# A change to a kernel

A Trainium2 kernel in raw Bass. Each change is traced through the code before it is run; then its result is given, and at the end why.

## The inputs

From the reference program:

~~~python
kernel_name = 'mk_adaln_d1_jaxref_r8_2db6c0'
_drawn_inputs = setup_inputs
def setup_inputs(seed: int=0):
    np.random.seed(seed)
    _w = jnp.asarray
    def _L0_attn_setup():
        import jax, jax.numpy as jnp
        import numpy as np
        BH = 32
        BW = 32
        key = jax.random.key(seed)
        k1, k2, k3, k4 = jax.random.split(key, 4)
        B, S, K, N = (2, 256, 512, 512)
        data = jax.random.normal(k1, (B, S, K), dtype=jnp.float32)
        weight = jax.random.normal(k2, (N, K), dtype=jnp.float32) * 0.02
        bias = jax.random.normal(k3, (N,), dtype=jnp.float32) * 0.02
        Nb, Kb = (N // BH, K // BW)
        block_on = jax.random.uniform(k4, (Nb, Kb)) < 0.3
        mask = jnp.repeat(jnp.repeat(block_on, BH, axis=0), BW, axis=1).astype(jnp.int32)
        return {'data': data, 'mask': mask, 'weight': weight, 'bias': bias}
    _L0_attn_in = _L0_attn_setup()
    def _L0_ffn_setup():
        import jax, jax.numpy as jnp
        import numpy as np
        DIM = 512
        HID = 1376
        R = 16
        SCALING = 32.0 / 16.0
        def _lora_linear(x, w, a, b):
            base = jnp.einsum('bsd,od->bso', x, w)
            low = jnp.einsum('bsr,or->bso', jnp.einsum('bsd,rd->bsr', x, a), b)
            return base + low * SCALING
        key = jax.random.key(seed)
        ks = jax.random.split(key, 10)
        s_in = 1.0 / np.sqrt(DIM)
        s_hid = 1.0 / np.sqrt(HID)
        return {'x': jax.random.normal(ks[0], (4, 256, DIM), jnp.float32), 'w1': jax.random.normal(ks[1], (HID, DIM), jnp.float32) * s_in, 'w3': jax.random.normal(ks[2], (HID, DIM), jnp.float32) * s_in, 'w2': jax.random.normal(ks[3], (DIM, HID), jnp.float32) * s_hid, 'lora_A1': jax.random.normal(ks[4], (R, DIM), jnp.float32) * s_in, 'lora_B1': jax.random.normal(ks[5], (HID, R), jnp.float32) * 0.02, 'lora_A3': jax.random.normal(ks[6], (R, DIM), jnp.float32) * s_in, 'lora_B3': jax.random.normal(ks[7], (HID, R), jnp.float32) * 0.02, 'lora_A2': jax.random.normal(ks[8], (R, HID), jnp.float32) * s_hid, 'lora_B2': jax.random.normal(ks[9], (DIM, R), jnp.float32) * 0.02}
    _L0_ffn_in = _L0_ffn_setup()
    _L0_c = _w((lambda *s: np.random.randn(*s).astype(np.float32) * 0.05)(2, 512))
    _L0_wmod = _w((lambda *s: np.random.randn(*s).astype(np.float32) * 0.05)(512, 6 * 512) * 512 ** (-0.5))
    _d = {'L0_attn_data': _L0_attn_in['data'], 'L0_attn_mask': _L0_attn_in['mask'], 'L0_attn_weight': _L0_attn_in['weight'], 'L0_attn_bias': _L0_attn_in['bias'], 'L0_ffn_w1': _L0_ffn_in['w1'], 'L0_ffn_w3': _L0_ffn_in['w3'], 'L0_ffn_w2': _L0_ffn_in['w2'], 'L0_ffn_lora_A1': _L0_ffn_in['lora_A1'], 'L0_ffn_lora_B1': _L0_ffn_in['lora_B1'], 'L0_ffn_lora_A3': _L0_ffn_in['lora_A3'], 'L0_ffn_lora_B3': _L0_ffn_in['lora_B3'], 'L0_ffn_lora_A2': _L0_ffn_in['lora_A2'], 'L0_ffn_lora_B2': _L0_ffn_in['lora_B2'], 'L0_c': _L0_c, 'L0_wmod': _L0_wmod}
    _x0 = _d['L0_attn_data']
    _d['L0_attn_data'] = jax.random.normal(jax.random.fold_in(jax.random.key(seed), 1), (2, 512, 512), dtype=_x0.dtype)
    del _x0
    return _d
def setup_inputs(seed=0):
    import zlib
    import numpy as np
    out = dict(_drawn_inputs(seed))
    spreads = {}
    factors = {'L0_attn_bias': 8.0}
    for name, (base, spread) in spreads.items():
        noise = np.random.default_rng([zlib.crc32(name.encode()), seed]).standard_normal(out[name].shape)
        drawn = base * np.exp(spread * noise) if base else spread * noise
        out[name] = jnp.asarray(drawn.astype(out[name].dtype))
    for name, factor in factors.items():
        out[name] = (out[name] * factor).astype(out[name].dtype)
    return out
~~~

## The kernel

This version passes the check below. Parts that the changes do not touch are left out, as marked.

~~~python
from contextlib import ExitStack
import numpy as np
import concourse.bass as bass
from concourse import mybir
P = 128
ALU = mybir.AluOpType
ACT = mybir.ActivationFunctionType
AX = mybir.AxisListType
F32 = mybir.dt.float32
F32R = mybir.dt.float32r
I32 = mybir.dt.int32
B, S, D, HID, R = 2, 512, 512, 1376, 16
# ... lines 13 to 16 left out
KT = D // P
T = S // P
TILES = B * T
NORMS = 2 * TILES
HT = -(-HID // P)
WIDTH = [min(P, HID - j * P) for j in range(HT)]
NB = D // BLOCK
HALF = D // 2
SLOTS = 4
WARM_MATMULS = 12
RANKS = 4 * R
QUAD = 32
SHIFT_A, SCALE_A, GATE_A, SHIFT_F, SCALE_F, GATE_F = range(6)
A2_COLS = -(-HT // 2) * P
LORA_B2, LORA_B13 = 0, 2 * D
LORA_A13 = LORA_B13 + HID
# ... lines 33 to 40 stand in the diff
SELECT, UV_SELECT = 0, KT
KEEP_B = UV_SELECT + 2 * QUAD
KEEP_A, KEEP_UV, HALF_ON = KEEP_B + 1, KEEP_B + 2, KEEP_B + 3
CONST_COLS = HALF_ON + 2
ORDER = (2, 3, 0, 1)
NORM_A, NORM_F = (0, 2), (1, 3)
X1_POOL = (0, 1)
# ... lines 48 to 59 stand in the diff
            jobs.append(("turn", STEP_TURN[s]))
    return jobs
SIDE_JOBS = side_jobs()
SIDE = {job: n for n, job in enumerate(SIDE_JOBS)}
def build(nc, x, x_cols, mask, weight, bias, ffn, lora, c, wmod_ca, wmod_sa, wmod, identity, blocks, consts, out):
    x_rows = x.rearrange("(b p t) d -> b p t d", b=B, p=P)
    out_rows = out.rearrange("b (p t) d -> b p t d", p=P)
    wmod_rows = wmod.rearrange("(k p) n -> p k n", p=P)
    with ExitStack() as ctx:
        def sb(name, shape, dt=F32, at=ctx):
            return at.enter_context(nc.sbuf_tensor(name, shape, dt))
        def sem(name):
            return ctx.enter_context(nc.semaphore(name))
        xt = sb("xt", [P, B, T, D])
        ht_hi = [sb(f"ht_hi{b}", [P, KT, S], F32R) for b in range(B)]
        ht_lo = [sb(f"ht_lo{b}", [P, KT, S], F32R) for b in range(B)]
        work = sb("work", [P, T, D])
        raw = sb("raw", [P, SLOTS, D])
# ... lines 78 to 80 left out
        gate_row = sb("gate_row", [P, D])
        gates_f = sb("gates_f", [P, P])
        parts = sb("parts", [P, LORA_COLS], F32R)
        b13 = sb("b13", [P, 2, P], F32R)
        shift = sb("shift", [P, KT, B])
        one_plus = sb("one_plus", [P, KT, B])
        stats = sb("stats", [P, 4, 2, 6])
# ... lines 88 to 93 stand in the diff
                up_hi.append(sb(f"w13_hi{j}", [P, KT, 2, WIDTH[j]], F32R, at))
                up_lo.append(sb(f"w13_lo{j}", [P, KT, 2, WIDTH[j]], F32R, at))
                down_hi.append(sb(f"w2_hi{j}", [P, D], F32R, at))
                down_lo.append(sb(f"w2_lo{j}", [P, D], F32R, at))
        up_hi, up_lo, down_hi, down_lo = [], [], [], []
        weight_tiles(range(1), ctx)
        with ExitStack() as early:
            wa_hi, wa_lo = [None] * B, [None] * B
            for b in (1, 0):
                wa_hi[b] = sb(f"wa_hi{b}", [P, KT, D], F32R, early)
# ... lines 104 to 110 stand in the diff
            wa = sb("wa", [P, KT, D], at=early)
            mask_sb = sb("mask_sb", [P, KT, D], I32, at=early)
            mask_part = sb("mask_part", [P, KT * NB], at=early)
            block_on = sb("block_on", [P, KT * NB], at=early)
            ct = sb("ct", [P, KT, B], at=early)
            silu_c = sb("silu_c", [P, KT, QUAD], at=early)
            uv_cols = sb("uv_cols", [P, KT, QUAD], at=early)
            norm_cols = sb("norm_cols", [P, T, QUAD + ROWS], F32R, early)
            mod_rows = sb("mod_rows", [P, HALF], at=early)
            gates_a = sb("gates_a", [P, P], at=early)
            block_ones = sb("block_ones", [P, P], at=early)
            hbuf = sb("hbuf", [P, 2, S], at=early)
            const = sb("const", [P, CONST_COLS], at=early)
            lora_raw = sb("lora_raw", [P, LORA_RAW], at=early)
# ... lines 125 to 130 stand in the diff
        up_a = ctx.enter_context(nc.psum_tensor("up_a", [P, S], F32))
        up_b = ctx.enter_context(nc.psum_tensor("up_b", [P, S], F32))
        side = [ctx.enter_context(nc.psum_tensor(f"side{n}", [P, 512], F32)) for n in range(2)]
        attn = [[side[0], side[1], acc[0], acc[1]], [acc[2], acc[3], acc[0], acc[1]]]
        c_loaded = sem("c_loaded")
        blocks_loaded = sem("blocks_loaded")
        const_loaded = sem("const_loaded")
# ... lines 138 to 148 left out
        lora_loaded = [sem(f"lora_loaded{n}") for n in range(len(LORA_CUTS))]
# ... lines 150 to 156 left out
        half_on_ready = sem("half_on_ready")
        parts_high_ready = sem("parts_high_ready")
        parts_ready = sem("parts_ready")
# ... lines 160 to 167 left out
        ca_out = sem("ca_out")
# ... lines 169 to 193 left out
        gate_spread = sem("gate_spread")
        gate_copied = sem("gate_copied")
        gate_row_loaded = [[sem(f"gate_row_loaded{n}_{b}") for b in range(B)] for n in range(2)]
        stats_ready = [sem(f"stats_ready{i}") for i in range(4)]
        moments_ready = [sem(f"moments_ready{i}") for i in range(4)]
# ... lines 199 to 204 stand in the diff
        h_by_dve = sem("h_by_dve")
        high_ready = sem("high_ready")
        low_by_pool = sem("low_by_pool")
        low_by_dve = sem("low_by_dve")
        attn_out = sem("attn_out")
# ... lines 210 to 213 left out
        merge_out = sem("merge_out")
        merged = sem("merged")
        w_high_ready = sem("w_high_ready")
        w_ready = sem("w_ready")
# ... lines 218 to 227 left out
        stored = sem("stored")
        def f32(ap):
            return ap.bitcast(F32)
        def x_chunk(b, k):
            return (work, raw)[b][:, k]
# ... lines 233 to 239 stand in the diff
                return src, up_hi[j][:, half], up_lo[j][:, half]
            return raw[0:WIDTH[j], r % SLOTS], down_hi[j][0:WIDTH[j]], down_lo[j][0:WIDTH[j]]
        def lora_place(n):
            start = sum(hi - lo for lo, hi in LORA_CUTS[n // LORA_EARLY * LORA_EARLY:n])
            return lora_raw[:, start:start + LORA_CUTS[n][1] - LORA_CUTS[n][0]]
        def turn_bank(q):
            return (up_a, up_b, side[0], side[1])[q]
        def merge_bank(r):
            return (up_b, up_a)[r] if r < FIRST_MERGES else side[SIDE[("merge", r)] % 2]
        def h_done(q):
            by_dve = sum(n in WHOLE_DVE for n in range(q + 1))
            return (h_by_dve, by_dve) if q in WHOLE_DVE else (h_by_act, q + 1 - by_dve)
        def x1_done(i):
            by_pool = sum(m in X1_POOL for m in range(i + 1))
            return (x1_by_pool, by_pool) if i in X1_POOL else (x1_by_dve, i + 1 - by_pool)
        def x2_done(n):
            by_pool = sum(m in X2_POOL for m in range(n + 1))
# ... lines 257 to 259 left out
        def moments_bank(b):
            return side[SIDE[("moments", 1)] % 2] if b else up_b
# ... lines 262 to 270 left out
        def _(sp):
            def load_x(b):
                for t in range(T):
                    sp.dma_start(xt[:, b, t], x_rows[b, :, t]).then_inc(x_loaded[b][t], 16)
            def load_x_chunk(b, k):
                sp.dma_start(x_chunk(b, k), x_cols[b, :, k]).then_inc(xc_loaded[b][k], 16)
            def load_lora(n):
                lo, hi = LORA_CUTS[n]
                if n == LORA_EARLY:
                    sp.wait_ge(parts_ready, LORA_EARLY)
                sp.dma_start(lora_place(n), lora[:, lo:hi]).then_inc(lora_loaded[n], 16)
            def load_mod(lo, hi, loaded):
                sp.dma_start(wmod_sb[:, :, (lo - GATE_A) * D:(hi - GATE_A) * D], wmod_rows[:, :, lo * D:hi * D]
                             ).then_inc(loaded, 16)
            for k in range(KT):
                sp.dma_start(mask_sb[:, k], mask[:, k]).then_inc(mask_loaded[k], 16)
                if k < 2:
                    at = slice(1, KT) if k else slice(0, 1)
                    sp.dma_start(ca_sb[:, at], wmod_ca[:, at]).then_inc(ca_loaded[k], 16)
                sp.dma_start(wa[:, k], weight[:, k]).then_inc(wa_loaded[k], 16)
# ... lines 291 to 293 left out
            sp.dma_start(sa_sb[:], wmod_sa).then_inc(sa_loaded, 16)
            for k in range(1, KT):
                load_x_chunk(1, k)
            load_mod(GATE_A, SHIFT_F, wmod_ga_loaded)
            load_lora(0)
            load_lora(1)
            load_x(1)
# ... lines 301 to 308 stand in the diff
                    for n in range(LORA_EARLY, len(LORA_CUTS)):
                        load_lora(n)
                if r >= SLOTS:
                    sp.wait_ge(w_ready, r - SLOTS + 1)
                else:
                    sp.wait_ge(x_low_ready[1], r + 1)
                sp.dma_start(raw[:, r % SLOTS], ffn[r]).then_inc(raw_loaded[r % SLOTS], 16)
            for b in range(B):
                sp.wait_ge(*((down_gated, T) if b else (gates_ready, 2)))
                load_gates(sp, 1, b)
            for n in range(TILES):
                sp.wait_ge(*x2_done(n))
                sp.dma_start(out_rows[n // T, :, n % T], xt[:, n // T, n % T]).then_inc(stored, 16)
            sp.wait_ge(stored, 16 * TILES)
        @block.gpsimd
        def _(pool):
# ... lines 325 to 328 left out
            for n, power in enumerate((-0.5, 0.5)):
                nc.gpsimd.memset(exponent[:, n], power).then_inc(exponent_ready, 1)
            def root(i, at, deviation=False):
                n, count = at.stop, at.stop - at.start
                pool.wait_ge(moments_ready[i], n)
                nc.gpsimd.tensor_scalar(rstd[:, i, at], moments[:, i, at, 1], EPS, None, ALU.add
                                        ).then_inc(variance_ready[i], count)
                pool.wait_ge(variance_ready[i], n)
                if deviation:
                    nc.gpsimd.tensor_tensor(moments[:, i, at, 1], rstd[:, i, at], exponent[:, 1, 0:count], ALU.pow
                                            ).then_inc(deviation_ready, 1)
                    pool.wait_ge(deviation_ready, NORM_A.index(i) + 1)
                nc.gpsimd.tensor_tensor(rstd[:, i, at], rstd[:, i, at], exponent[:, 0, 0:count], ALU.pow
                                        ).then_inc(rstd_ready[i], count)
# ... lines 343 to 346 left out
            def low(t):
                pool.wait_ge(high_ready, KT + t + 1)
                src = work[:, t].rearrange("p (k s) -> p k s", k=KT)
                tile = (slice(None), slice(None), slice(t * P, (t + 1) * P))
                nc.gpsimd.tensor_tensor(ht_lo[1][tile], src, f32(ht_hi[1][tile]), ALU.subtract
# ... lines 352 to 361 stand in the diff
                                            half_on[:, n:n + 1], None, ALU.mult).then_inc(b13_ready, 1)
            def add_x1(i):
                pool.wait_ge(attn_gated, i + 1)
                t = ORDER[i]
                nc.gpsimd.tensor_tensor(xt[:, 0, t], mid[t], xt[:, 0, t], ALU.add).then_inc(x1_by_pool, 1)
            def add_x2(n):
                b, t = divmod(n, T)
                pool.wait_ge(down_gated, n + 1)
                nc.gpsimd.tensor_tensor(xt[:, b, t], work[:, t], xt[:, b, t], ALU.add).then_inc(x2_by_pool, 1)
# ... lines 371 to 378 left out
            root(NORM_F[0], slice(0, 2))
            root(NORM_F[0], slice(2, T))
# ... lines 381 to 385 left out
            root(NORM_F[1], slice(0, 2))
            spread(5)
            root(NORM_F[1], slice(2, T))
# ... lines 389 to 401 left out
        def _(act):
# ... lines 403 to 405 left out
            act.dma_start(const[:], consts).then_inc(const_loaded, 16)
            act.wait_ge(bias_cleared, 1)
            for b in range(B):
                act.dma_start(bias_sb[2 * b + 1:2 * b + 2], bias).then_inc(bias_loaded, 16)
# ... lines 410 to 412 left out
            def ca_evacuate(n):
                act.wait_ge(ca_out, n + 1)
                if n:
                    act.wait_ge(ca_cols_out, 1)
                rows = P if n else QUAD
                nc.scalar.activation(mod_rows[0:rows, 0:P], up_b[0:rows, 0:P], ACT.Copy).then_inc(ca_rows_ready, 1)
# ... lines 419 to 429 left out
            def masked_weight_high(b, k):
                act.wait_ge(wa_masked, k + 1)
                act.wait_ge(ca_ready, 2 if k else 1)
                nc.scalar.activation(wa_hi[b][:, k], wa[:, k], ACT.Identity, scale=scale_col(b, k)
# ... lines 434 to 441 left out
            def gate_abs(n):
                act.wait_ge(gate_out, n + 1)
                act.wait_ge(*((cols_out, 1) if n else (sa_cols_out, 1)))
                nc.scalar.activation(mod_rows[:, 0:P], gate_bank(n)[:, 0:P], ACT.Abs, scale=2.0
                                     ).then_inc(gate_abs_ready, 1)
            def high(q):
# ... lines 448 to 450 left out
                nc.scalar.activation(ht_hi[0][:, q], turn_bank(q)[:], ACT.Identity, bias=shift[:, q, 0:1],
                                     scale=one_plus[:, q, 0:1]).then_inc(high_ready, 1)
            def whole(q):
                act.wait_ge(high_ready, q + 1)
                act.wait_ge(low_by_dve, q - 1)
                nc.scalar.activation(hbuf[:, q % 2], turn_bank(q)[:], ACT.Identity, bias=shift[:, q, 0:1],
                                     scale=one_plus[:, q, 0:1]).then_inc(h_by_act, 1)
            def modulate_tile(t):
# ... lines 459 to 461 left out
                for k in range(KT):
                    last = nc.scalar.activation(
                        work[:, t, k * P:(k + 1) * P], src[:, k * P:(k + 1) * P], ACT.Identity,
                        bias=shift[:, k, 1:2], scale=one_plus[:, k, 1:2])
                last.then_inc(h_by_act, 1)
                act.wait_ge(*h_done(KT + t))
# ... lines 468 to 473 stand in the diff
                nc.scalar.activation(dst, src, ACT.Copy).then_inc(w_high_ready, 1)
            def lora_high(n):
                lo, hi = LORA_CUTS[n]
                act.wait_ge(lora_loaded[n], 16)
                nc.scalar.activation(parts[:, lo:hi], lora_place(n), ACT.Copy).then_inc(parts_high_ready, 1)
# ... lines 479 to 490 left out
            masked_weight_high(1, 2)
            masked_weight_high(1, 3)
            x_high(1, 0)
            sa_evacuate()
            x_high(1, 1)
# ... lines 496 to 519 stand in the diff
                act.wait_ge(h1_out, s + 1)
                if s:
# ... lines 522 to 536 stand in the diff
        def _(dve):
            nc.vector.memset(f32(g_hi[0][:]), 1.0).then_inc(warm_ready, 1)
            def moment(i, n, src):
                if n >= 2:
                    dve.wait_ge(moments_ready[i], n - 1)
                nc.vector.bn_stats(stats[:, i, n % 2], src).then_inc(stats_ready[i], 1)
                dve.wait_ge(stats_ready[i], n + 1)
                nc.vector.bn_aggr(moments[:, i, n], stats[:, i, n % 2]).then_inc(moments_ready[i], 1)
            def moment_a(b, t):
                dve.wait_ge(x_loaded[b][t], 16)
                moment(NORM_A[b], t, xt[:, b, t])
            def norm(b, n, t):
                i = NORM_F[b]
# ... lines 550 to 555 stand in the diff
                cols = norm_cols[:, :, b * QUAD:b * QUAD + ROWS].rearrange("p t (v c) -> p t v c", v=2)
                nc.vector.tensor_copy(cols[:, :, :, 0:2], moments[:, NORM_A[b]].unsqueeze(3).broadcast_to([P, T, 2, 2])
                                      ).then_inc(norm_high_ready, 1)
                dve.wait_ge(norm_high_ready, b + 1)
                nc.vector.tensor_tensor(cols[:, :, :, 2], moments[:, NORM_A[b]], f32(cols[:, :, :, 0]), ALU.subtract
                                        ).then_inc(norm_cols_ready, 1)
# ... lines 562 to 566 left out
            def whole(q):
                dve.wait_ge(high_ready, q + 1)
                nc.vector.tensor_scalar(hbuf[:, q % 2], turn_bank(q)[:], one_plus[:, q, 0:1], shift[:, q, 0:1],
                                        ALU.mult, ALU.add).then_inc(h_by_dve, 1)
# ... lines 571 to 597 left out
            def mask_weight(k):
# ... lines 599 to 605 left out
                nc.vector.tensor_tensor(tile, tile, block_on[:, blocks].unsqueeze(2).broadcast_to([P, NB, BLOCK]),
                                        ALU.mult).then_inc(wa_masked, 1)
            def masked_weight_low(b, k):
                dve.wait_ge(wa_high_ready[b], k + 1)
                nc.vector.scalar_tensor_tensor(wa_lo[b][:, k], wa[:, k], scale_col(b, k), f32(wa_hi[b][:, k]),
                                               ALU.mult, ALU.subtract).then_inc(wa_low_ready[b], 1)
            def uv_sum():
                dve.wait_ge(uv_out, 1)
                dve.wait_ge(bias_loaded, 16 * B)
                nc.vector.tensor_tensor(uv_rows[:], up_a[:], bias_sb[:], ALU.add).then_inc(uv_rows_ready, 1)
            def uv_split():
                dve.wait_ge(uv_high_ready, 1)
                dve.wait_ge(const_loaded, 16)
                nc.vector.scalar_tensor_tensor(uv_parts[:], f32(uv_parts[:]), const[0:2 * QUAD, KEEP_UV:KEEP_UV + 1],
                                               up_a[0:2 * QUAD], ALU.mult, ALU.add).then_inc(uv_ready, 1)
            def gates_of(n):
# ... lines 622 to 624 left out
                                        ).then_inc(gate_sign_ready, 1)
                dve.wait_ge(gate_sign_ready, n + 1)
                nc.vector.scalar_tensor_tensor(dst[:], mod_rows[:, 0:P], 2 * GATE_MIN, dst[:], ALU.max, ALU.mult
                                               ).then_inc(gates_ready, 1)
            def lora_part(n):
                lo, hi = LORA_CUTS[n]
                keep = KEEP_A if n in LORA_A else KEEP_B
                dve.wait_ge(parts_high_ready, n + 1)
                nc.vector.scalar_tensor_tensor(parts[:, lo:hi], f32(parts[:, lo:hi]), const[:, keep:keep + 1],
                                               lora_place(n), ALU.mult, ALU.add).then_inc(parts_ready, 1)
            def attn_gate(b, i):
                t = ORDER[i]
                dve.wait_ge(attn_out, b * T + i + 1)
                dve.wait_ge(rstd_ready[NORM_A[b]], T)
                if b:
                    dve.wait_ge(gate_row_loaded[0][b], 16 * KT)
# ... lines 641 to 643 left out
                nc.vector.scalar_tensor_tensor(mid[b * T + t], attn[b][t][:], rstd[:, NORM_A[b], t:t + 1], gate_row_a[b],
                                               ALU.mult, ALU.mult).then_inc(attn_gated, 1)
            def add_x1(b, i):
                t = ORDER[i]
                dve.wait_ge(attn_gated, b * T + i + 1)
# ... lines 649 to 656 stand in the diff
                nc.vector.scalar_tensor_tensor(w, merge_bank(r)[0:rows, 0:cols], SCALING, w,
                                               ALU.mult, ALU.add).then_inc(merged, 1)
            def weight_low(r):
                src, high, low_part = weight_parts(r)
                dve.wait_ge(w_high_ready, r + 1)
                nc.vector.tensor_tensor(low_part, src, f32(high), ALU.subtract).then_inc(w_ready, 1)
            def down_end(n):
                b, t = divmod(n, T)
# ... lines 665 to 668 left out
                nc.vector.tensor_tensor(work[:, t], acc[t][:], gate_row[:], ALU.mult).then_inc(down_gated, 1)
# ... lines 670 to 672 left out
                nc.vector.tensor_tensor(xt[:, b, t], work[:, t], xt[:, b, t], ALU.add).then_inc(x2_by_dve, 1)
# ... lines 674 to 692 left out
            for t in range(T):
                moment_a(0, t)
            masked_weight_low(1, 1)
            norm_parts(0)
            columns_sa()
            masked_weight_low(1, 2)
# ... lines 699 to 748 stand in the diff
                        attn_gate(1, i)
# ... lines 750 to 762 stand in the diff
                        add_x1(1, i)
                elif s in (2, 3):
                    for t in (2 * s - 4, 2 * s - 3):
                        dve.wait_ge(x1_by_dve, T - len(X1_POOL) + ORDER.index(t) + 1)
                        moment(NORM_F[1], t, xt[:, 1, t])
                if s in (3, 4):
                    for t in (2 * s - 6, 2 * s - 5):
                        norm(1, t, t)
                if s == HT:
# ... lines 772 to 776 left out
        def _(pe):
            def free_side(job):
# ... lines 779 to 781 left out
                else:
                    kind, index = SIDE_JOBS[n - 2]
                    if kind == "moments":
                        pe.wait_ge(norm_rows_ready, 2)
                    elif kind == "gate":
                        pe.wait_ge(gates_ready, 2)
                    elif kind == "turn":
                        pe.wait_ge(*h_done(KT + index))
                    else:
# ... lines 791 to 797 stand in the diff
                    pe.wait_ge(attn_gated, T)
                dst = turn_bank(q)
                for t in range(T):
                    last = nc.tensor.transpose(dst[:, t * P:(t + 1) * P], work[:, t, q * P:(q + 1) * P], ident[:])
# ... lines 802 to 808 stand in the diff
            def rows_ca(n):
                pe.wait_ge(ca_loaded[n], 16)
                for k in range(KT):
                    for q in range(1, KT) if n else (0,):
                        last = nc.tensor.matmul(up_b[q * QUAD:(q + 1) * QUAD, 0:P], silu_c[:, k], ca_sb[:, q, k],
                                                start=(k == 0), stop=(k == KT - 1))
                last.then_inc(ca_out, 1)
            def columns_ca(n):
                pe.wait_ge(ca_rows_ready, n + 1)
                rows = P if n else QUAD
                nc.tensor.transpose(up_b[:, (n + 1) * P:(n + 1) * P + rows], mod_rows[0:rows, 0:P],
                                    ident[0:rows, 0:rows]).then_inc(ca_cols_out, 1)
# ... lines 821 to 839 left out
            def uv_select():
                pe.wait_ge(uv_rows_ready, 1)
                pe.wait_ge(const_loaded, 16)
                nc.tensor.matmul(up_a[0:2 * QUAD], const[:, UV_SELECT:UV_SELECT + 2 * QUAD], uv_rows[:],
                                 start=True, stop=True).then_inc(uv_selected, 1)
            def turn_moments(b):
# ... lines 846 to 848 left out
                dst = free_side(("moments", 1)) if b else up_b
# ... lines 850 to 853 left out
            def mod_rows_f():
                pe.wait_ge(wmod_f_loaded, 16)
                pe.wait_ge(gate_copied, 1)
                for k in range(KT):
                    for q in range(4):
                        at = ((SHIFT_F, SCALE_F)[q // 2] - GATE_A) * D + q % 2 * HALF
# ... lines 860 to 867 left out
            def gate_rows(n):
                at = ((GATE_F if n else GATE_A) - GATE_A) * D
# ... lines 870 to 881 left out
            def spread_gate():
                pe.wait_ge(gates_ready, 1)
                pe.wait_ge(norm_rows_ready, 1)
                for q in range(KT):
                    last = nc.tensor.matmul(up_b[:, q * P:(q + 1) * P],
                                            const[:, SELECT + q:SELECT + q + 1].broadcast_to([P, P]),
# ... lines 888 to 896 left out
            def attend(b, k, m, tiles):
# ... lines 898 to 905 left out
                for t in tiles:
                    if b and k == 0 and m == 0 and t in ORDER[0:2]:
                        pe.wait_ge(attn_gated, ORDER.index(t) + 1)
                    nc.tensor.matmul(attn[b][t][:], h[b][:, k, t * P:(t + 1) * P], w[b][:, k],
                                     start=(k == 0 and m == 0), stop=False)
            def attend_end(b):
                pe.wait_ge(norm_rows_ready, b + 1)
                pe.wait_ge(uv_ready, 1)
                rows = slice(b * QUAD, b * QUAD + ROWS)
                for t in ORDER:
# ... lines 916 to 922 stand in the diff
                elif r == 1:
                    pe.wait_ge(uv_ready, 1)
                else:
                    free_side(("merge", r))
                dst = merge_bank(r)
                if n < 2:
                    pe.wait_ge(b13_ready, 2 * (j + 1))
                    for k in range(KT // 2):
                        at = LORA_A13 + (n * KT // 2 + k) * P
# ... lines 932 to 949 stand in the diff
                        nc.tensor.matmul(dst[0:w], w_part[j][:, k, n], ht_hi[b][:, k],
                                         start=(m == 0 and k == 0), stop=False)
            def up_rest(s, n, dst, signal):
                b, j = divmod(s, HT)
                w = WIDTH[j]
# ... lines 955 to 959 left out
                last.then_inc(signal, 1)
            def up(s, n, dst, signal):
                up_high(s, n, dst)
                up_rest(s, n, dst, signal)
            def down(s, t):
# ... lines 965 to 971 stand in the diff
                nc.tensor.matmul(acc[t][:], hi, down_hi[j][0:w], start=(j == 0), stop=False)
                nc.tensor.matmul(acc[t][:], hi, down_lo[j][0:w], start=False, stop=False)
                last = nc.tensor.matmul(acc[t][:], lo, down_hi[j][0:w], start=False, stop=(j == HT - 1))
                if j == HT - 1:
                    last.then_inc(down_out, 1)
# ... lines 977 to 1033 left out
            pe.wait_ge(parts_ready, 2)
            merge(0)
            for m in range(3):
                attend(1, 3, m, last_two)
            merge(1)
            for q in range(KT):
                turn(q)
            for s in range(B * HT):
                more = s + 1 < HT
                if s == HT:
                    pe.wait_ge(high_ready, KT + T)
                    pe.wait_ge(low_by_pool, T)
                pe.wait_ge(*((silu_ready, s) if s else h_done(0)))
                if s:
                    up(s, 0, up_a, h1_out)
                else:
                    up_high(0, 0, up_a)
# ... lines 1051 to 1063 stand in the diff
                else:
                    up_rest(0, 1, up_b, h3_out)
# ... lines 1066 to 1073 stand in the diff
                if s in STEP_TURN:
                    turn_tile(STEP_TURN[s])
            for t in range(T):
                down(B * HT - 1, t)
def launch_inputs(x, mask, weight, bias, w1, w3, w2, a1, b1, a3, b3, a2, b2, c, wmod):
    def by_feature(m):
        return m.reshape(KT, P, -1).transpose(1, 0, 2)
# ... lines 1081 to 1088 stand in the diff
    for n, (a, b) in enumerate(((a1, b1), (a3, b3))):
        rows = slice(n * RANKS, (n + 1) * RANKS)
        lora[rows, LORA_B13:LORA_B13 + HID] = stack(b.T)
        lora[rows, LORA_A13:LORA_A13 + D] = stack(a)
        lora[rows, LORA_B2 + n * D:LORA_B2 + (n + 1) * D] = stack(b2.T)
    for j, w in enumerate(WIDTH):
        at = LORA_A2 + (j // 2) * P
# ... lines 1096 to 1100 left out
    for n in range(2):
        consts[:, HALF_ON + n] = p // RANKS == n
    for q in range(KT):
        consts[q * QUAD, SELECT + q] = 1.0
    for b in range(B):
        rows = slice(b * QUAD, b * QUAD + ROWS)
        consts[rows, KEEP_UV] = -(np.arange(ROWS) % 3 == 1).astype(np.float32)
# ... lines 1108 to 1110 left out
    return {
        "x": x.reshape(B * S, D),
        "x_cols": x.reshape(B, P, T, KT, P).transpose(0, 4, 3, 2, 1).reshape(B, P, KT, S),
        "mask": by_feature(mask.T),
        "weight": by_feature(weight.T),
        "bias": bias.reshape(1, D),
        "ffn": ffn,
        "lora": lora,
        "c": by_feature(c.T),
        "wmod_ca": wmod[:, SCALE_A * D:GATE_A * D].reshape(KT, P, KT, P).transpose(1, 2, 0, 3),
        "wmod_sa": by_feature(wmod[:, SHIFT_A * D:SCALE_A * D]),
# ... lines 1122 to 1126 left out
def kernel(L0_attn_data, L0_attn_mask, L0_attn_weight, L0_attn_bias, L0_ffn_w1, L0_ffn_w3, L0_ffn_w2,
# ... lines 1128 to 1140 left out
    out = nc.dram_tensor("out", (B, S, D), F32, kind="ExternalOutput").ap()
    build(nc, out=out, **args)
    return run_bass_kernel_spmd(nc, [arrays], core_ids=[0]).results[0]["out"]
~~~

## The check

Each version is built for the chip and then run in the instruction-level simulator with its race detector on. The run must end, and the outputs must be finite and agree with the reference within bounds. A version can fail by a data race, a semaphore race, a deadlock, NaN or inf, wrong values, a read of memory that it has not written, or a refusal by the build. The simulator fills memory that was never written with NaN and refuses most reads of bytes that still belong to an earlier tile.

## Change 1, to the kernel above

~~~diff
--- before.py
+++ after.py
@@ -33,8 +33,8 @@
 LORA_A2 = LORA_A13 + D
 LORA_COLS = LORA_A2 + A2_COLS
 LORA_EARLY = 3
-LORA_CUTS = [(LORA_B13, LORA_B13 + 2 * P), (LORA_A13, LORA_A2 + P), (LORA_B2, LORA_B13),
-             (LORA_B13 + 2 * P, LORA_A13), (LORA_A2 + P, LORA_COLS)]
+LORA_CUTS = [(LORA_B13, LORA_B13 + 2 * P), (LORA_A13, LORA_A2 + P), (LORA_B13 + 2 * P, LORA_A13),
+             (LORA_B2, LORA_B13), (LORA_A2 + P, LORA_COLS)]
 LORA_A = (1, 4)
 LORA_RAW = sum(hi - lo for lo, hi in LORA_CUTS[0:LORA_EARLY])
 ROWS = 6
@@ -48,12 +48,20 @@
 WHOLE_DVE = (0, 1)
 X2_POOL = (0, 1, 2, T, T + 2)
 STEP_TURN = {4: 0, 5: 1, 6: 2, 7: 3}
-MERGES = [("merge", r) for r in range(3 * HT)]
+PIECES = [(0, 0), (0, 1)]
+for tile in range(1, HT):
+    PIECES += [(tile, 0), (tile, 1), (tile - 1, 2)]
+PIECES.append((HT - 1, 2))
 FIRST_MERGES = 2
+def piece(j, n):
+    return PIECES.index((j, n))
+def step_pieces(s):
+    up = [piece(s + 1, 0), piece(s + 1, 1)] if s + 1 < HT else []
+    return up + [piece(s, 2)]
 def side_jobs():
-    jobs = [MERGES[2]]
+    jobs = []
     for s in range(HT):
-        jobs += MERGES[3 * (s + 1):3 * (s + 2)]
+        jobs += [("merge", r) for r in step_pieces(s)]
         if s == 0:
             jobs += [("gate", 1), ("moments", 1)]
         if s in STEP_TURN:
@@ -88,6 +96,7 @@
         moments = sb("moments", [P, 4, T, 2])
         rstd = sb("rstd", [P, 4, T])
         exponent = sb("exponent", [P, 2, T])
+        centre = sb("centre", [P, 2])
         half_on = sb("half_on", [P, 2])
         def weight_tiles(js, at):
             for j in js:
@@ -104,7 +113,6 @@
                 wa_lo[b] = sb(f"wa_lo{b}", [P, KT, D], F32R, early)
             ca_sb = sb("ca_sb", [P, KT, KT, P], at=early)
             sa_sb = sb("sa_sb", [P, KT, D], at=early)
-            uv_rows = sb("uv_rows", [P, D], at=early)
             uv_parts = sb("uv_parts", [2 * QUAD, D], F32R, early)
             norm_rows = sb("norm_rows", [2 * QUAD, S], F32R, early)
             wmod_sb = sb("wmod_sb", [P, KT, 4 * D], at=early)
@@ -125,6 +133,7 @@
             ident = sb("ident", [P, P], at=early)
         weight_tiles(range(1, HT), ctx)
         bias_sb = gate_row
+        uv_rows = g
         mid = [wa[:, t] for t in range(T)] + [work[:, t] for t in range(T)]
         gate_row_a = [mask_sb[:, b].bitcast(F32) for b in range(B)]
         acc = [ctx.enter_context(nc.psum_tensor(f"acc{t}", [P, D], F32)) for t in range(T)]
@@ -199,6 +208,8 @@
         exponent_ready = sem("exponent_ready")
         variance_ready = [sem(f"variance_ready{i}") for i in range(4)]
         rstd_ready = [sem(f"rstd_ready{i}") for i in range(4)]
+        centre_ready = sem("centre_ready")
+        normed_by_act = sem("normed_by_act")
         normed = sem("normed")
         turned = sem("turned")
         h_by_act = sem("h_by_act")
@@ -233,7 +244,7 @@
         def scale_col(b, k):
             return uv_cols[:, k, 2 * b:2 * b + 1]
         def weight_parts(r):
-            j, n = divmod(r, 3)
+            j, n = PIECES[r]
             if n < 2:
                 half = slice(n * KT // 2, (n + 1) * KT // 2)
                 src = raw[:, r % SLOTS, 0:KT * WIDTH[j]].rearrange("p (k m n) -> p k m n", k=KT // 2, m=2)
@@ -301,8 +312,8 @@
             load_mod(SHIFT_F, GATE_F, wmod_f_loaded)
             for r in range(3 * HT):
                 if r == 2:
+                    load_lora(2)
                     load_mod(GATE_F, GATE_F + 1, wmod_gf_loaded)
-                    load_lora(2)
                 elif r == 4:
                     sp.wait_ge(gates_ready, 1)
                     load_gates(sp, 0, 1)
@@ -352,10 +363,10 @@
                                         ).then_inc(low_by_pool, 1)
             def spread(j):
                 w = WIDTH[j]
-                pool.wait_ge(parts_ready, 1 if j < 2 else LORA_EARLY + 1)
+                pool.wait_ge(parts_ready, 1 if j < 2 else LORA_EARLY)
                 pool.wait_ge(half_on_ready, 1)
                 if j:
-                    pool.wait_ge(merge_out, 3 * (j - 1) + 2)
+                    pool.wait_ge(merge_out, piece(j - 1, 1) + 1)
                 for n in range(2):
                     nc.gpsimd.tensor_scalar(b13[:, n, 0:w],
                                             f32(parts[:, LORA_B13 + j * P:LORA_B13 + j * P + w]),
@@ -468,6 +479,10 @@
                 act.wait_ge(attn_out, TILES)
                 nc.scalar.activation(ht_hi[1][:, :, t * P:(t + 1) * P], work[:, t].rearrange("p (k s) -> p k s", k=KT),
                                      ACT.Copy).then_inc(high_ready, 1)
+            def norm(i):
+                act.wait_ge(centre_ready, i + 1)
+                nc.scalar.activation(work[:, ORDER[i]], xt[:, 0, ORDER[i]], ACT.Identity, bias=centre[:, i:i + 1],
+                                     scale=rstd[:, NORM_F[0], i:i + 1]).then_inc(normed_by_act, 1)
             def weight_high(r):
                 act.wait_ge(merged, r + 1)
                 src, dst, _ = weight_parts(r)
@@ -496,24 +511,23 @@
             x_high(1, 2)
             x_high(1, 3)
             gate_abs(0)
+            lora_high(0)
             norm_rows_evacuate(0)
             uv_high()
+            lora_high(1)
             act.wait_ge(gate_spread, 1)
             nc.scalar.activation(gate_row_a[0], up_b[:], ACT.Copy).then_inc(gate_copied, 1)
-            lora_high(0)
-            lora_high(1)
             mod_evacuate()
             weight_high(0)
+            norm(0)
+            norm(1)
+            weight_high(1)
             lora_high(2)
-            weight_high(1)
             for q in range(KT):
                 high(q)
             for q in range(KT):
                 if q not in WHOLE_DVE:
                     whole(q)
-            weight_high(2)
-            for n in range(LORA_EARLY, len(LORA_CUTS)):
-                lora_high(n)
             for s in range(B * HT):
                 w = WIDTH[s % HT]
                 more = s + 1 < HT
@@ -522,15 +536,18 @@
                     act.wait_ge(g_low_ready, s)
                 nc.scalar.activation(g[0:w], up_a[0:w], ACT.Silu).then_inc(silu_ready, 1)
                 if more:
-                    weight_high(3 * (s + 1))
-                    weight_high(3 * (s + 1) + 1)
+                    weight_high(piece(s + 1, 0))
+                    weight_high(piece(s + 1, 1))
+                if s == 0:
+                    lora_high(LORA_EARLY)
                 act.wait_ge(g_ready, s + 1)
                 nc.scalar.activation(g_hi[s % 2][0:w], g[0:w], ACT.Copy).then_inc(g_high_ready, 1)
-                if more:
-                    weight_high(3 * (s + 1) + 2)
+                if s < HT:
+                    weight_high(piece(s, 2))
                 if s == 0:
                     gate_abs(1)
                     norm_rows_evacuate(1)
+                    lora_high(LORA_EARLY + 1)
                 if s in STEP_TURN:
                     modulate_tile(STEP_TURN[s])
         @block.vector
@@ -550,6 +567,10 @@
                 dve.wait_ge(rstd_ready[i], n + 1)
                 nc.vector.tensor_scalar(work[:, t], xt[:, b, t], moments[:, i, n, 0:1], rstd[:, i, n:n + 1],
                                         ALU.subtract, ALU.mult).then_inc(normed, 1)
+            def centres():
+                dve.wait_ge(rstd_ready[NORM_F[0]], 2)
+                nc.vector.scalar_tensor_tensor(centre[:], moments[:, NORM_F[0], 0:2, 0], -1.0, rstd[:, NORM_F[0], 0:2],
+                                               ALU.mult, ALU.mult).then_inc(centre_ready, 2)
             def norm_parts(b):
                 dve.wait_ge(deviation_ready, b + 1)
                 dve.wait_ge(norm_cols_cleared, 1)
@@ -649,8 +670,9 @@
                 nc.vector.tensor_tensor(xt[:, b, t], mid[b * T + t], xt[:, b, t], ALU.add).then_inc(x1_by_dve, 1)
             def merge(r):
                 src, _, _ = weight_parts(r)
-                rows = WIDTH[r // 3] if r % 3 == 2 else P
-                cols = D if r % 3 == 2 else KT * WIDTH[r // 3]
+                j, n = PIECES[r]
+                rows = WIDTH[j] if n == 2 else P
+                cols = D if n == 2 else KT * WIDTH[j]
                 dve.wait_ge(raw_loaded[r % SLOTS], 16 * (r // SLOTS + 1))
                 dve.wait_ge(merge_out, r + 1)
                 w = raw[0:rows, r % SLOTS, 0:cols]
@@ -699,50 +721,45 @@
             uv_sum()
             gates_of(0)
             masked_weight_low(1, 3)
-            moment_a(1, 0)
+            lora_part(0)
+            nc.vector.tensor_copy(half_on[:], const[:, HALF_ON:HALF_ON + 2]).then_inc(half_on_ready, 1)
             uv_split()
-            moment_a(1, 1)
-            nc.vector.tensor_copy(half_on[:], const[:, HALF_ON:HALF_ON + 2]).then_inc(half_on_ready, 1)
+            lora_part(1)
             for i in range(T):
                 attn_gate(0, i)
             for i in range(T):
                 if i not in X1_POOL:
                     add_x1(0, i)
-            lora_part(0)
-            lora_part(1)
             for i in range(T):
                 dve.wait_ge(*x1_done(i))
                 moment(NORM_F[0], i, xt[:, 0, ORDER[i]])
                 if i == 1:
                     columns_f()
+            centres()
             merge(0)
-            for i in range(2):
-                norm(0, i, ORDER[i])
             merge(1)
-            for i in range(2, T):
-                norm(0, i, ORDER[i])
-            moment_a(1, 2)
+            norm(0, 2, ORDER[2])
+            norm(0, 3, ORDER[3])
             weight_low(0)
             weight_low(1)
-            lora_part(2)
-            moment_a(1, 3)
-            norm_parts(1)
+            moment_a(1, 0)
             for q in range(KT):
                 if q in WHOLE_DVE:
                     whole(q)
                 low(q)
-            merge(2)
+            lora_part(2)
             for s in range(B * HT):
                 w = WIDTH[s % HT]
                 more = s + 1 < HT
-                if s + 1 <= HT:
-                    weight_low(3 * (s + 1) - 1)
+                if 1 <= s <= HT:
+                    weight_low(piece(s - 1, 2))
                 if more:
-                    merge(3 * (s + 1))
-                    merge(3 * (s + 1) + 1)
-                    weight_low(3 * (s + 1))
-                    weight_low(3 * (s + 1) + 1)
+                    for n in range(2):
+                        merge(piece(s + 1, n))
+                    for n in range(2):
+                        weight_low(piece(s + 1, n))
                 if s == 0:
+                    moment_a(1, 1)
                     lora_part(LORA_EARLY)
                 elif s == 1:
                     for i in range(T):
@@ -750,13 +767,16 @@
                 dve.wait_ge(silu_ready, s + 1)
                 dve.wait_ge(h3_out, s + 1)
                 nc.vector.tensor_tensor(g[0:w], up_b[0:w], g[0:w], ALU.mult).then_inc(g_ready, 1)
-                if more:
-                    merge(3 * (s + 1) + 2)
+                if s < HT:
+                    merge(piece(s, 2))
                 dve.wait_ge(g_high_ready, s + 1)
                 nc.vector.tensor_tensor(g_lo[s % 2][0:w], g[0:w], f32(g_hi[s % 2][0:w]),
                                         ALU.subtract).then_inc(g_low_ready, 1)
                 if s == 0:
+                    moment_a(1, 2)
+                    moment_a(1, 3)
                     gates_of(1)
+                    norm_parts(1)
                     lora_part(LORA_EARLY + 1)
                 elif s == 1:
                     for i in range(T):
@@ -791,7 +811,8 @@
                         pe.wait_ge(merged, index + 1)
                 return side[n % 2]
             def turn(q):
-                pe.wait_ge(normed, T)
+                pe.wait_ge(normed, 2)
+                pe.wait_ge(normed_by_act, 2)
                 if q == 0:
                     pe.wait_ge(merged, FIRST_MERGES)
                 elif q == 2:
@@ -802,7 +823,7 @@
                 last.then_inc(turned, 1)
             def turn_tile(t):
                 dst = free_side(("turn", t))
-                pe.wait_ge(normed, T + t + 1)
+                pe.wait_ge(normed, 2 + t + 1)
                 for k in range(KT):
                     last = nc.tensor.transpose(dst[:, k * P:(k + 1) * P], work[:, t, k * P:(k + 1) * P], ident[:])
                 last.then_inc(turned, 1)
@@ -916,7 +937,7 @@
                     nc.tensor.matmul(attn[b][t][:], norm_rows[rows, t * P:(t + 1) * P], uv_parts[rows],
                                      start=False, stop=True).then_inc(attn_out, 1)
             def merge(r):
-                j, n = divmod(r, 3)
+                j, n = PIECES[r]
                 w = WIDTH[j]
                 if r == 0:
                     pe.wait_ge(cols_ready, 1)
@@ -932,18 +953,17 @@
                         last = nc.tensor.matmul(dst[:, k * 2 * w:(k + 1) * 2 * w], parts[:, at:at + P],
                                                 b13[:, :, 0:w], start=True, stop=True)
                 else:
-                    if j == 2:
-                        pe.wait_ge(parts_ready, len(LORA_CUTS))
+                    pe.wait_ge(parts_ready, LORA_EARLY + 1 if j < 2 else len(LORA_CUTS))
                     at, b2 = LORA_A2 + (j // 2) * P, LORA_B2 + j % 2 * D
                     last = nc.tensor.matmul(dst[0:w], parts[:, at:at + w], parts[:, b2:b2 + D], start=True, stop=True)
                 last.then_inc(merge_out, 1)
             def up_high(s, n, dst):
                 b, j = divmod(s, HT)
                 w = WIDTH[j]
-                pe.wait_ge(w_high_ready, 3 * j + 2)
+                pe.wait_ge(w_high_ready, piece(j, 1) + 1)
                 for m, w_part in enumerate((up_hi, up_lo)):
                     if m == 1:
-                        pe.wait_ge(w_ready, 3 * j + 2)
+                        pe.wait_ge(w_ready, piece(j, 1) + 1)
                     for k in range(KT):
                         if s == 0 and m == 0:
                             pe.wait_ge(high_ready, k + 1)
@@ -965,7 +985,7 @@
                 b, j = divmod(s, HT)
                 w = WIDTH[j]
                 pe.wait_ge(g_low_ready, s + 1)
-                pe.wait_ge(w_ready, 3 * j + 3)
+                pe.wait_ge(w_ready, piece(j, 2) + 1)
                 if j == 0:
                     pe.wait_ge(*((down_gated, t + 1) if b else (attn_gated, T + t + 1)))
                 hi, lo = (h[s % 2][0:w, t * P:(t + 1) * P] for h in (g_hi, g_lo))
@@ -1051,13 +1071,11 @@
                     pe.wait_ge(*h_done(1))
                     up_high(0, 1, up_b)
                     up_rest(0, 0, up_a, h1_out)
-                    pe.wait_ge(parts_ready, LORA_EARLY)
-                    merge(2)
                 if s == 1:
                     attend_end(1)
                 if more:
-                    merge(3 * (s + 1))
-                    merge(3 * (s + 1) + 1)
+                    merge(piece(s + 1, 0))
+                    merge(piece(s + 1, 1))
                 if s:
                     pe.wait_ge(g_ready, s)
                     up(s, 1, up_b, h3_out)
@@ -1066,8 +1084,8 @@
                 for t in range(T):
                     if s:
                         down(s - 1, t)
-                    if t == 1 and more:
-                        merge(3 * (s + 1) + 2)
+                    if t == 1 and s < HT:
+                        merge(piece(s, 2))
                 if s == 0:
                     gate_rows(1)
                     turn_moments(1)
@@ -1081,8 +1099,9 @@
     ffn = np.zeros((3 * HT, P, D), np.float32)
     for j, w in enumerate(WIDTH):
         both = np.stack([by_feature(up[j * P:j * P + w].T) for up in (w1, w3)], axis=2)
-        ffn[3 * j:3 * j + 2, :, 0:KT * w] = both.reshape(P, 2, KT * w).transpose(1, 0, 2)
-        ffn[3 * j + 2, 0:w] = w2[:, j * P:j * P + w].T
+        for n in range(2):
+            ffn[piece(j, n), :, 0:KT * w] = both.reshape(P, 2, KT * w)[:, n]
+        ffn[piece(j, 2), 0:w] = w2[:, j * P:j * P + w].T
     def stack(rows):
         return np.tile(rows, (RANKS // R, 1))
     lora = np.zeros((P, LORA_COLS), np.float32)
~~~

### Trace

1. Hunks in order.
- `LORA_CUTS`: cuts 2 and 3 swap, so `LORA_RAW` changes.
- `PIECES`, `piece`, `step_pieces`, `side_jobs`: a new piece order and new side-bank indices.
- `centre` and two semaphores are added. `uv_rows` becomes `g`, and the early buffers shift.
- `weight_parts`, `merge`, `ffn`: indexed through `PIECES`.
- SP: `load_lora(2)` moves ahead of `load_mod(GATE_F...)`.
- `spread`: new waits on `parts_ready` and `merge_out`.
- ACT: `norm(0)` and `norm(1)` are added; the `lora_high` and `weight_high` calls move.
- DVE: `centres` is added; the `lora_part`, half_on copy, `moment_a`, `norm_parts`, `merge` and `weight_low` calls move.
- PE: `turn` and `turn_tile` counts, `merge` waits, `up` and `down` thresholds.

2. Piece order. `PIECES` gives 0=(0,0), 1=(0,1), 2=(1,0), 3=(1,1), 4=(0,2), 5=(2,0), 6=(2,1), 7=(1,2), ..., 29=(10,0), 30=(10,1), 31=(9,2), 32=(10,2). PE merges run 0, 1; s=0: 2, 3, 4; s=1: 5, 6, 7; s=9: 29, 30, 31; s=10: 32. DVE `merge` and ACT `weight_high` follow the same order. DVE `weight_low` runs 0, 1; s=0: 2, 3; s=1: 4, 5, 6; s=10: 31; s=11: 32. Every counter is therefore met in index order, and `ffn` is packed by `piece`.

3. Raw slots. Load r waits `w_ready >= r - 3`. Load 4 needs 1, load 8 needs 5 (`weight_low(4)` at s=1, with merge 8 at s=2), and load 32 needs 29. None of these waits on its own consumer.

4. Lora cuts. The first three are 256 + 640 + 1120 = 2016 columns. The late pair is 1024 + 640 = 1664, which fits. `load_lora(3)` waits `parts_ready` 3, after the DVE reads of the first three, and those follow the ACT reads. `spread(2)` and later need cut 2, hence `parts_ready` 3. Piece (0,2) needs B2, cut 3, hence `LORA_EARLY + 1`; j=2 needs all five. These hold.

5. Side banks. The jobs are merges 2, 3, 4, then gate at index 3 and moments at index 4. PE issues them in that order: merges 2 and 3, merge 4 at t=1, `gate_rows(1)`, `turn_moments(1)`. Merge 5 waits gates, merge 6 waits moments through `free_side`. The first two jobs' wait is left out of the print.

6. Do shifted weight tiles hit live early buffers? Each full tile takes 12288 bytes. Tile 1 covers `wa_hi[1]` and half of `wa_lo[1]`, and its first write follows merge 2, behind the attention matmuls on PE. Tile 5 starts at early offset 49152, now `uv_parts` and `norm_rows`, last read by `attend_end(1)` at s=1; tile 5 is written at s=4. `wmod_sb` lies under tiles 5 to 7, and `mask_sb`, `const` and `lora_raw` under tiles 8 and later. Space shrinks, since 2048 bytes go and 384 come.

7. `uv_rows = g`. DVE writes it in `uv_sum`, and PE reads it in `uv_select`. ACT's first Silu into `g` waits `h1_out` 1, from a later matmul on the PE queue; the Trainium skill's TensorE page says matmuls complete in program order. That closes the reuse.

8. ACT `norm`. `centre` = -mean·rstd, so Identity yields (x - mean)·rstd. `centres` waits `rstd_ready` 2, which follows moments 0 and 1, which follow x1 tiles 2 and 3. ACT waits `centre_ready`. `turn` waits `normed` 2 and `normed_by_act` 2, and `turn_tile` waits `2 + t + 1`. The counts agree, and the [P, 1] operands are legal.

9. Deadlock at s=0. DVE merges 2 and 3 need `spread(1)`; ACT `weight_high(3)` then `lora_high(3)`; DVE `lora_part(3)`; PE merge 4; DVE merge 4; ACT `weight_high(4)`, `gate_abs(1)`. `norm_parts(1)` precedes `lora_part(4)`, and `lora_high(4)` follows `norm_rows_evacuate(1)`, so that chain runs. One point stays open: `moment_a(1, 3)` now follows merges 2 and 3, so Pool's root for `NORM_A[1]` must come after `spread(1)`. Those Pool lines are left out.

10. The moved DVE reads of `const`. The new order is `uv_sum()`, `gates_of(0)`, `masked_weight_low(1, 3)`, `lora_part(0)`, half_on copy, `uv_split()`. `lora_part` reads `const[:, keep:keep + 1]` after waiting only `parts_high_ready`. The half_on copy reads `const[:, HALF_ON:HALF_ON + 2]` with no wait of its own. The printed DVE wait `dve.wait_ge(const_loaded, 16)` is in `uv_split`. Before the change both reads followed `uv_split`; now both precede it.

11. Does another chain order the const DMA before `lora_part(0)`? Its signal comes from ACT `lora_high(0)`, which waits `lora_loaded[0]` and follows `gate_abs(0)`. ACT issued the const DMA, but issue is not completion. `gate_abs(0)` waits PE `gate_out`. The printed PE wait on `const_loaded` is in `uv_select`, whose result ACT takes in `uv_high`, now after `lora_high(0)`. It would help only if PE ran `uv_select` before `gate_rows(0)`; that sequence is left out. ACT's order, `gate_abs(0)` then `uv_high`, suggests the opposite.

12. Could `bias_loaded`, awaited in `uv_sum`, stand in? The bias DMAs follow const on the ACT queue. The Trainium skill's DMA page says completion is not FIFO per issuing engine and that a dependent access needs the first DMA's own semaphore. So it does not order the const bytes. No printed line closes the pair.

13. Weighing. Piece order, slots, lora cuts, layout and the new norm path hold. The unordered pair is the const DMA write against `lora_part(0)` and the half_on copy on DVE, which a race detector reports even where the load lands early in time. Second is a possible deadlock through unseen Pool order. The forecast is a data race on `const`, tempered by the omitted PE and DVE lines that might carry an earlier wait.

Verdict before the run: it fails with a data race (chance of passing: 42 in 100).

### Result

The version failed with a data race.

~~~text
RaceCondition: Single-core race (core 0)
READ(const) without proper synchronization with prior op WRITE(const) that updates const_loaded to 16, but this READ only waited on const_loaded >= 0. The prior op is SDMA packets on HWDGE queue of Activation (qActDynamicHW) engines 0,1,2,3,4,5,6,7,8,9,10,11,12,13,14,15 (#3 on engine 0).
Prior Instruction I-312 : ACT DMACopy out=[dt.float32@const_set:[[73, 128], [1, 73]]] in=[dt.float32@in_consts_set:[[73, 128], [1, 73]]] queue=qActDynamicHW mode=Copy oob_is_err=True cce_op=AluOpType.bypass single_packet=False ant_dge_precooked=True  update:S[const_loaded]+=16
Current Instruction I-725 : DVE TensorScalarPtr wait:S[parts_high_ready]>=1 out=[dt.float32r@parts_set+1024:[[3680, 128], [1, 256]]] in=[dt.float32@parts_set+1024:[[3680, 128], [1, 256]], dt.float32@const_set+68:[[73, 128], [1, 1]], dt.float32@lora_raw_set:[[2016, 128], [1, 256]]] op0=AluOpType.mult reverse0=False op1=AluOpType.add reverse1=False apply_transpose=False is_tensor_scalar_addr=False is_scalar_tensor_tensor=True is_tensor_tensor_scan=False negate_second_output=False  update:S[parts_ready]++1
~~~

## Trying a fix

Steps 10 and 11 found this fault: I-725 is `lora_part(0)` reading column 68, `KEEP_B`, of `const`, while I-312 owes `const_loaded` 16 and DVE has waited for 0. A wait at the head of `lora_part` also covers the half_on copy that follows.

~~~diff
--- before.py
+++ after.py
@@ -651,4 +651,5 @@
                 lo, hi = LORA_CUTS[n]
                 keep = KEEP_A if n in LORA_A else KEEP_B
+                dve.wait_ge(const_loaded, 16)
                 dve.wait_ge(parts_high_ready, n + 1)
                 nc.vector.scalar_tensor_tensor(parts[:, lo:hi], f32(parts[:, lo:hi]), const[:, keep:keep + 1],
~~~

The first `lora_part` now waits for the full count of the const DMA, and the half_on copy and `uv_split` come later on DVE, so all three reads are ordered. ACT issues that DMA near its start and DVE supplies nothing it needs beyond early work, so no cycle is added. The remaining risk is a hidden fault: the unprinted Pool order of the `NORM_A[1]` root against `spread(1)`, which could deadlock with the later `moment_a(1, 3)`. Chance of passing: 77 in 100.

The patched version passed the check.

The run confirms that the race on `const` is gone and that the check ends; the patched version was not run on a chip. The wait cures the fault, and the later calls of `lora_part` find it already met. No part of the change is given up. The forecast's "so no cycle is added" leaned on left-out lines of ACT and DVE, and its feared Pool deadlock did not occur.

## Why change 1 failed

The deciding rule comes from the message together with the Trainium skill's DMA page: the full increment of a DMA's own semaphore shows that its data has landed, its issue does not, and completion is not FIFO per issuing engine. Before the change, `uv_split()` ran earlier on DVE, and its wait on `const_loaded` covered both moved reads.

A chip has no ordering here either, so a late load would give wrong `parts`; how often that happens was not run.

The trace in hindsight. Step 10 decided it, and steps 11 and 12 correctly rejected the substitutes; the message settles the doubt that steps 11 and 13 left about unprinted PE and DVE lines.

One figure falls short. Step 6 says "2048 bytes go and 384 come": `lora_raw` grows by 96 columns, 384 bytes, but `centre` adds 8 more, making 392. Space still shrinks.

Step 9 left a deadlock open because of unprinted Pool lines. The patched version keeps `moment_a(1, 3)` after merges 2 and 3, and its run ended, so that deadlock is not there. Steps 5 and 7 also leaned on left-out lines: the first jobs' waits and the declaration of `g`.

To carry over. When an edit moves a read of a DMA-loaded buffer ahead of the function that held that engine's wait for the load, check that a wait for that load's full count still comes before the read, either earlier on the same engine or on another engine whose later signal the reader waits for. The half_on copy needs no wait of its own, because the wait in `lora_part(0)` precedes it on DVE. A wait on another DMA of the same queue is no sure replacement for it: here the wait on `bias_loaded` did not cover `const`.
